# A change to a kernel

A Trainium2 kernel in raw Bass. Each change is traced through the code before it is run; then its result is given, and at the end why.

## The inputs

From the reference program:

~~~python
kernel_name = 'mk_adj_ffn_d1_adj_r2_6eced2'
~~~

The reference program's inputs, by name, type and shape:

~~~text
x: float32 [2048, 512]
adj: float32 [2048, 2048]
L0_ffn_shared_w1: float32 [1024, 512]
L0_ffn_shared_w2: float32 [512, 1024]
L0_ffn_expert_w1: float32 [8, 1024, 512]
L0_ffn_expert_w2: float32 [8, 512, 1024]
L0_ffn_router_w: float32 [8, 512]
L0_ffn_ln_gamma: float32 [512]
L0_ffn_ln_beta: float32 [512]
~~~

## The kernel

This version passes the check below. Parts that the changes do not touch are left out, as marked.

~~~python
from contextlib import ExitStack
import concourse.bass as bass
from concourse import mybir
ALU = mybir.AluOpType
ACT = mybir.ActivationFunctionType
F32 = mybir.dt.float32
F16 = mybir.dt.float16
BF16 = mybir.dt.bfloat16
I32 = mybir.dt.int32
I16 = mybir.dt.int16
AX_X = mybir.AxisListType.X
ds = bass.ds
P = 128
N = 2048
D = 512
F = 1024
E = 8
UNITS = E + 1
NT = N // P
DB = D // P
FB = F // P
EPS = 1e-5
QMIN = 1e-5
Z_GROUPS = [(0, 8, (0, 1, 2, 3, 4, 5, 6, 7)), (8, 4, (0, 1, 2, 3)), (12, 4, (0, 1, 4, 5))]
Y_GROUPS = [(0, 6), (6, 6), (12, 4)]
G0_COLS = Z_GROUPS[0][1] * P
REST = N - G0_COLS
UNROLL = 4
A_SCALE = 256.0
U_SCALE = 16.0
CHUNK = 1024
CHUNKS = UNITS * F * D // (P * CHUNK)
ROUNDS = 4
ROUND_STEPS = 2 * NT // ROUNDS
EARLY = 6
EARLY_W1 = 2
EARLY0 = CHUNKS - ROUNDS * EARLY
MACROS = 12
STEPS = len(Y_GROUPS) * NT // MACROS
IDLE = 8
MIXED = 4
ROUTED_TILES = N // P + E - 1
TILES = NT + ROUTED_TILES
BASE_W = D + 1
RING = 6
AHEAD = RING - 1
PAD = N
ROUTE_TILE = 12
def build(nc, x, adj, adj_t, w1, w2, router_t, gamma, beta, out):
    with ExitStack() as ctx:
        def sb(name, shape, dt):
            return ctx.enter_context(nc.sbuf_tensor(name, shape, dt))
        def sem(name):
            return ctx.enter_context(nc.semaphore(name))
        x1_dram = nc.dram_tensor("x1_scratch", [N, D], F32, kind="Internal").ap()
        h_dram = nc.dram_tensor("h_scratch", [N + P, 2 * D], F16, kind="Internal").ap()
        base_dram = nc.dram_tensor("base_scratch", [N + P, BASE_W], F32, kind="Internal").ap()
        s2_dram = nc.dram_tensor("s2_scratch", [UNITS, D], F32, kind="Internal").ap()
# ... lines 59 to 62 left out
        HALF = REST // 2
# ... lines 64 to 66 left out
        a_in = region[:, o:o + 4 * 2 * N].bitcast(F32).rearrange("p (b n) -> p b n", b=4); o += 8 * N
        t_in = region[:, o:o + 2 * 2 * N].bitcast(F32).rearrange("p (b n) -> p b n", b=2)
# ... lines 69 to 71 left out
        xhat = zreg[:, :].bitcast(F32).rearrange("p (t d) -> p t d", t=NT)
# ... lines 73 to 79 left out
        HL = Y_GROUPS[0][1] * P
# ... lines 81 to 93 left out
        SLOTS = 4
# ... lines 95 to 98 left out
        part = [work[:, 0:2 * HALF], work[:, 2 * HALF:4 * HALF], hb[:, 0, :], hb[:, 1, :]]
        part = [v.rearrange("p (h n) -> p h n", h=2) for v in part]
# ... lines 101 to 107 left out
        mv4 = sb("mv4", [P, UNROLL, 2], F32)
        r4 = sb("r4", [P, 4, UNROLL], F32)
# ... lines 110 to 113 left out
        power = sb("power", [P, UNROLL], F32)
# ... lines 115 to 126 left out
        def late(shape, dt=F32):
            n = 1
            for v in shape:
                n *= v
            words = n if dt != F16 else n // 2
            v = zf[:, taken[0]:taken[0] + words]
            taken[0] += words
            v = v.bitcast(dt) if dt != F32 else v
            return v.rearrange("p (a b) -> p a b", a=shape[0]) if len(shape) == 2 else v
# ... lines 136 to 163 left out
        before = sb("before", [P, E, E], F32)
        unit = sb("unit", [1, TILES], I32)
        bank = [ctx.enter_context(nc.psum_tensor(f"bank{i}", [P, 512], F32)) for i in range(8)]
# ... lines 167 to 175 left out
        x_in = [sem("x_in0"), sem("x_in1")]
        small_in = sem("small_in")
        a_loaded = [sem(f"a_loaded{i}") for i in range(4)]
        t_loaded = [sem(f"t_loaded{i}") for i in range(2)]
# ... lines 180 to 182 left out
        xh_seq = sem("xh_seq")
        xab_ok = sem("xab_ok")
        nm_ok = sem("nm_ok")
        xv_ok = sem("xv_ok")
        xr_ok = sem("xr_ok")
        xc_ok = sem("xc_ok")
        xn_ok = sem("xn_ok")
        sum_ok = sem("sum_ok")
        rest_ok = sem("rest_ok")
        shi_ok = sem("shi_ok")
        slo_ok = sem("slo_ok")
        deg_seq = sem("deg_seq")
        deg_ok = sem("deg_ok")
        deg_root = sem("deg_root")
        dinv_ok = sem("dinv_ok")
        uhi_ok = sem("uhi_ok")
# ... lines 199 to 270 left out
        adj_j = adj.rearrange("(j p) n -> j p n", p=P)
        adjt_j = adj_t.rearrange("(j p) n -> j p n", p=P)
        x_t = x.rearrange("(t p) d -> p t d", p=P)
# ... lines 274 to 276 left out
        XOPS = 2 * UNROLL
        LN_OPS = 3
        WOPS = 3
        EARLY_CHUNKS = ROUNDS * EARLY + 2 * EARLY_W1
        SHARED_CHUNKS = EARLY_CHUNKS + 4 * STEPS
        S2_FROM = (CHUNKS - 32, 0, 0)
        def slot_count(n, b):
            return (n - b) * 8
        def early_count(rnd):
            return EARLY if rnd < 2 else EARLY + EARLY_W1
        def early(rnd, s):
            if isinstance(rnd, int) and rnd < 2:
                return EARLY * rnd + s, 2, EARLY0 + EARLY * rnd + s
            q = 2 * EARLY + (EARLY + EARLY_W1) * (rnd - 2) + s
            return (q, 1, EARLY_W1 * (rnd - 2) + s) if s < EARLY_W1 else (q, 2, EARLY0 + EARLY * rnd + s - EARLY_W1)
        def early_at(q):
            rnd = 0
            while q >= early_count(rnd):
                q -= early_count(rnd)
                rnd += 1
            return early(rnd, q)
        def by_dma(q):
            return isinstance(q, int) and q < EARLY_CHUNKS and q % 2 == 1
        def turn_count(q):
            return q // 2 + 1 if isinstance(q, int) and q < EARLY_CHUNKS else q + 1 - EARLY_CHUNKS // 2
        def turn_bank(q, b):
            return q // 2 % 2 if isinstance(q, int) and q < EARLY_CHUNKS else b
        def later(g, m, s):
            q = EARLY_CHUNKS + STEPS * m + s
            if s == STEPS - 1:
                return q, 2, m
            if isinstance(m, int) and m == MIXED and s == STEPS - 2:
                return q, 2, EARLY0 - 1
            before = m <= MIXED if isinstance(m, int) else g == 0
            return q, 1, (2 * EARLY_W1 if before else 2 * EARLY_W1 - 1) + (STEPS - 1) * m + s
        block = ctx.enter_context(nc.Block())
        @block.sync
        def _(sp):
            def load_a(j, s, first):
                if not first:
                    sp.wait_ge(slo_ok, j - 3)
                sp.dma_start(a_in[:, s, :], adj_j[ds(j, 1), :, :].rearrange("a p n -> (a p) n")).then_inc(a_loaded[s], 16)
                if not (first and s < 2):
                    sp.wait_ge(rest_ok, j - 1)
                sp.dma_start(t_in[:, s % 2, :], adjt_j[ds(j, 1), :, :].rearrange("a p n -> (a p) n")
                             ).then_inc(t_loaded[s % 2], 16)
            load_a(0, 0, True)
            sp.dma_start(xhat[:, 0:UNROLL, :], x_t[:, 0:UNROLL, :]).then_inc(x_in[0], 16)
            def load_x(batch):
                sp.dma_start(xhat[:, ds(UNROLL * batch, UNROLL), :], x_t[:, ds(UNROLL * batch, UNROLL), :]
                             ).then_inc(x_in[1], 16)
            load_a(1, 1, True)
            load_x(1)
            for s in range(2, UNROLL):
                load_a(s, s, True)
            with sp.Fori(1, NT // UNROLL - 1) as i:
                for s in range(UNROLL):
                    load_a(UNROLL * i + s, s, False)
                    if s == 0:
                        load_x(i + 1)
            for s in range(UNROLL):
                load_a(NT - UNROLL + s, s, False)
            sp.dma_start(gb[:, 0, :], gamma.rearrange("(a d) -> a d", a=1).to_broadcast([P, D])).then_inc(small_in, 16)
            sp.dma_start(gb[:, 1, :], beta.rearrange("(a d) -> a d", a=1).to_broadcast([P, D])).then_inc(small_in, 16)
            sp.dma_start(rt[:, :, :], router_t.rearrange("(b p) e -> p b e", p=P)).then_inc(small_in, 16)
            def turn(q):
                q, kind, c = early_at(q)
                dst = (w1t if kind == 1 else w2t)[:, ds(c * CHUNK, CHUNK)]
                sp.wait_ge(tern_ok, q + 1)
                sp.dma_start(dst.bitcast(I16).rearrange("p (k r) -> p k r", r=P), steps16[:, q % 2, :], transpose=True
                             ).then_inc(turned, 16)
            def load_early(rnd, s):
                q, kind, c = early(rnd, s)
                if q >= 3:
                    sp.wait_ge(tern_ok, q - 2)
                    if by_dma(q - 3):
                        turn(q - 3)
                if kind == 1:
                    sp.dma_start(raw_early[q % 3].rearrange("p (a d) -> p a d", a=2),
                                 w1_c[c, :, :, :]).then_inc(early_loaded[q % 3], 16)
                else:
                    sp.dma_start(raw_early[q % 3], w2_c[c, :, :]).then_inc(early_loaded[q % 3], 16)
            def load_w(chunk, b):
                q, kind, c = chunk
                sp.wait_ge(tern_ok, q - 1)
                if kind == 1:
                    sp.dma_start(raw[:, b, :].rearrange("p (a d) -> p a d", a=2),
                                 w1_c[ds(c, 1), :, :, :].rearrange("c p b d -> (c p) b d")).then_inc(raw_loaded[b], 16)
                else:
                    sp.dma_start(raw[:, b, :], w2_c[ds(c, 1), :, :].rearrange("c p f -> (c p) f")
                                 ).then_inc(raw_loaded[b], 16)
# ... lines 368 to 370 left out
            def macro(g, m, first):
# ... lines 372 to 385 left out
                if g == 0:
                    if first:
                        sp.wait_ge(z_acc, 3)
                    sp.dma_start(xg_r[:, ds(3 * m, 3), :], x_t[:, ds(3 * m, 3), :]).then_inc(xg_in, 16)
            sp.wait_ge(z_acc, 1)
            def columns_of(n):
                return ht[n % RING].rearrange("p (k t) -> p k t", t=P)
            def load_shared(n):
                if n >= RING:
                    sp.wait_ge(m1_ok, n - RING + 1)
                    sp.wait_ge(r_ok, n - RING + 1)
                elif n >= 4:
                    sp.wait_ge(tr_ok, 2 * CHUNKS - EARLY_CHUNKS // 2)
                else:
                    sp.wait_ge(p2_step, 2 * NT + 2 * n + 2)
                sp.wait_ge(h_stored[n % 2], 16 * (n // 2) + 16)
                sp.dma_start(columns_of(n), h_dram[n * P:(n + 1) * P, :], transpose=True).then_inc(ht_in[n % RING], 16)
            def load_routed(n):
                sp.wait_ge(hrow_got[n % SLOTS], 16 * ((n - NT) // SLOTS) + 16)
                sp.wait_ge(m1_ok, n - RING + 1)
                sp.dma_start(columns_of(n), hslot[n % SLOTS], transpose=True).then_inc(ht_in[n % RING], 16)
# ... lines 407 to 434 left out
            def load_scale(n, b):
                u = sp.value_load(unit[0:1, ds(n, 1)], min_val=0, max_val=UNITS - 1)
                sp.wait_ge(y_ok, n - 1)
                sp.dma_start(s2bc[:, b, :], s2_dram[ds(u, 1), :].to_broadcast([P, D])).then_inc(s2_in[b], 16)
# ... lines 439 to 446 left out
        def _(pool):
            def pool_wait(s, value):
                pool.wait_ge(s, value)
                pool.sem_inc(pool_waits, 1)
            nc.gpsimd.memset(ident[:], 0.0).then_inc(const0, 1)
            nc.gpsimd.memset(ident2[:], 0.0).then_inc(const0, 1)
            nc.gpsimd.memset(ones[:], 1.0).then_inc(const0, 1)
            nc.gpsimd.memset(before[:, :, :], 1.0).then_inc(const0, 1)
            nc.gpsimd.memset(s2[:, :], 0.0).then_inc(const0, 1)
            pool.wait_ge(const0, 5)
            nc.gpsimd.affine_select(out=ident[:], in_=ident[:], compare_op=ALU.not_equal, fill=1.0, base=0,
                                    pattern=[[-1, P]], channel_multiplier=1).then_inc(consts, 1)
            nc.gpsimd.affine_select(out=ident2[:], in_=ident2[:], compare_op=ALU.not_equal, fill=2.0 * A_SCALE,
                                    base=0, pattern=[[-1, P]], channel_multiplier=1).then_inc(consts, 1)
            nc.gpsimd.affine_select(out=tri[:], in_=ones[:], compare_op=ALU.is_gt, fill=0.0, base=0,
                                    pattern=[[1, P]], channel_multiplier=-1).then_inc(consts, 1)
            nc.gpsimd.memset(unit[:, 0:NT], 0).then_inc(consts, 1)
            nc.gpsimd.memset(power[:, :], -0.5).then_inc(consts, 1)
            nc.gpsimd.affine_select(out=before[:, :, :], in_=before[:, :, :], compare_op=ALU.is_gt, fill=0.0, base=0,
                                    pattern=[[1, E], [-1, E]], channel_multiplier=0).then_inc(consts, 1)
            nc.gpsimd.iota(first_of[:, :], pattern=[[-1, E]], base=E, channel_multiplier=0,
                           allow_small_or_imprecise_dtypes=True).then_inc(consts, 1)
            pool.wait_ge(consts, 7)
            def x_root(batch):
                pool.wait_ge(xv_ok, batch + 1)
                nc.gpsimd.tensor_tensor(r4[:, 1, :], r4[:, 0, :], power[:, :], ALU.pow).then_inc(xr_ok, 1)
            def degree_root(j, b):
                pool.wait_ge(deg_ok, j + 1)
                nc.gpsimd.tensor_tensor(dv[:, b, 3:4], dv[:, b, 2:3], power[:, 0:1], ALU.pow).then_inc(deg_root, 1)
            degree_root(0, 0)
            x_root(0)
            with pool.Fori(0, NT // UNROLL - 1) as i:
                for s in range(UNROLL):
                    degree_root(UNROLL * i + s + 1, (s + 1) % 2)
                x_root(i + 1)
            for s in range(UNROLL - 1):
                degree_root(NT - UNROLL + s + 1, (s + 1) % 2)
            def norm_pair(t, alone=False):
                for r in range(2):
                    pool.wait_ge(ln_var, t + r + 1)
                    nc.gpsimd.tensor_tensor(rb[:, :, 1], rb[:, :, 0], power[:, 0:2], ALU.pow).then_inc(ln_root, 1)
                for b in range(2):
                    pool.wait_ge(ln_normed, t + b + 1)
                    nc.gpsimd.tensor_tensor(xb[:, b, :], xb[:, b, :], gb[:, 0, :], ALU.mult).then_inc(h_seq, 1)
                    pool.wait_ge(h_seq, t + b + 1)
                    nc.gpsimd.tensor_tensor(xb[:, b, :], xb[:, b, :], gb[:, 1, :], ALU.add).then_inc(h_ok, 1)
                for b in range(2):
                    if alone:
                        pool.wait_ge(h_ok, t + b + 1)
                        pool.wait_ge(h_stored[b], slot_count(t + b, b))
                        nc.gpsimd.tensor_copy(hb[:, b, 0:D], xb[:, b, :]).then_inc(hhi_ok, 1)
                    pool.wait_ge(hhi_ok, t + b + 1)
                    nc.gpsimd.tensor_tensor(hb[:, b, D:2 * D], xb[:, b, :], hb[:, b, 0:D],
                                            ALU.subtract).then_inc(hlo_ok, 1)
                for b in range(2):
                    pool_wait(hlo_ok, t + b + 1)
                    pool.dma_start(h_dram[ds((t + b) * P, P), :], hb[:, b, :]).then_inc(h_stored[b], 16)
            pool.wait_ge(small_in, 48)
            with pool.Fori(0, Y_GROUPS[2][0] // 2) as i:
                norm_pair(2 * i)
            norm_pair(12, True)
            norm_pair(14, True)
            pool.wait_ge(hlo_ok, NT)
            for b in range(2):
                pool.wait_ge(h_stored[b], 16 * NT // 2)
            nc.gpsimd.memset(zero_row, 0.0).then_inc(zero_ok, 1)
            pool.wait_ge(zero_ok, 1)
            pool.dma_start(h_dram[N:N + P, :], zero_row[:, 0:D].bitcast(F16)).then_inc(pads_stored, 16)
            pool.dma_start(base_dram[N:N + P, :], zero_row).then_inc(pads_stored, 16)
            nc.gpsimd.iota(tile_no, pattern=[[1, ROUTED_TILES]], base=0, channel_multiplier=0,
                           allow_small_or_imprecise_dtypes=True).then_inc(route_consts, 1)
            nc.gpsimd.iota(tok_pad, pattern=[[P, NT]], base=-PAD, channel_multiplier=1,
                           allow_small_or_imprecise_dtypes=True).then_inc(route_consts, 1)
            pool.wait_ge(tr_ok, 2 * CHUNKS - EARLY_CHUNKS // 2)
            nc.gpsimd.iota(lane_no, pattern=[[1, P], [0, NT]], base=0, channel_multiplier=0,
                           allow_small_or_imprecise_dtypes=True).then_inc(route_consts, 1)
            pool.wait_ge(pads_stored, 32)
            pool.wait_ge(lst_ok, 1)
            def tokens(n):
                return bass.IndirectOffsetOnAxis(ap=lst[:, n - NT:n - NT + 1], axis=0)
            def gather_h(n):
                if n >= NT + SLOTS:
                    pool_wait(ht_in[(n - SLOTS) % RING], 16 * ((n - SLOTS) // RING) + 16)
                pool.indirect_dma_start(out=hslot[n % SLOTS], out_offset=None, in_=h_dram,
                                        in_offset=tokens(n)).then_inc(hrow_got[n % SLOTS], 16)
            def gather_base(n):
                pool.indirect_dma_start(out=base_t[:, n % 2, :], out_offset=None, in_=base_dram,
                                        in_offset=tokens(n)).then_inc(base_got[n % 2], 16)
            def scatter(n):
                pool_wait(y_ok, n + 1)
                pool.indirect_dma_start(out=out, out_offset=tokens(n), in_=o_t[:, n % 2, :], in_offset=None,
                                        bounds_check=N - 1, oob_is_err=False).then_inc(out_stored[n % 2], 16)
            for n in range(NT, NT + SLOTS):
                gather_h(n)
            pool.wait_ge(gate_stored, 16)
            for b in range(2):
                pool_wait(y_stored[b], 16 * NT // 2)
# ... lines 544 to 552 left out
            for b in range(2):
                pool.wait_ge(out_stored[b], 16 * ((ROUTED_TILES + 1 - b) // 2))
        @block.scalar
        def _(act):
            def high_s(j, b, first):
                act.wait_ge(sum_ok, j + 1)
                if not first:
                    act.wait_ge(p1_step, j - 1)
                    act.wait_ge(slo_ok, j - 1)
                nc.scalar.activation(hl_z[:, b % 2, 0, :], a_in[:, b, 0:G0_COLS], ACT.Copy, scale=A_SCALE).then_inc(shi_ok, 1)
            def high_u(i, s):
                j = UNROLL * i + s
                xj = xhat[:, ds(j, 1), :].rearrange("p a d -> p (a d)")
                act.wait_ge(xc_ok, i + 1)
                nc.scalar.activation(xj, xj, ACT.Identity, bias=r4[:, 3, s:s + 1], scale=r4[:, 2, s:s + 1]).then_inc(xn_ok, 1)
                act.wait_ge(dinv_ok, j + 1)
                act.wait_ge(xn_ok, j + 1)
                nc.scalar.activation(u_hi[:, ds(j * D, D)], xj, ACT.Copy, scale=dinv[:, ds(j, 1)]).then_inc(uhi_ok, 1)
            def x_moment(batch, k):
                s = k % UNROLL
                n = 2 * UNROLL * (batch - 1) + k
                if k == 0:
                    act.wait_ge(x_in[1], 16 * batch)
                if not (isinstance(batch, int) and batch == 1 and k == 0):
                    act.wait_ge(xab_ok, n)
                xt = xhat[:, ds(UNROLL * batch + s, 1), :].rearrange("p a d -> p (a d)")
                if k < UNROLL:
                    nc.scalar.activation(junk[:, :], xt, ACT.Copy, accum_out=xsum[:, 0, s:s + 1]).then_inc(xab_ok, 1)
                else:
                    act.wait_ge(nm_ok, batch + 1)
                    nc.scalar.activation(junk[:, :], xt, ACT.Square, bias=mv4[:, s, 0:1],
                                         accum_out=xsum[:, 1, s:s + 1]).then_inc(xab_ok, 1)
            BEFORE = {3: (6, 7)}
            AFTER = {0: (0, 1, 2), 1: (3,), 2: (4, 5)}
            def stream_round(i, last):
                for s in range(UNROLL):
                    if not last:
                        for k in BEFORE.get(s, ()):
                            x_moment(i + 1, k)
                    high_s(UNROLL * i + s, s, isinstance(i, int) and i == 0 and s < 2)
                    high_u(i, s)
                    if not last:
                        for k in AFTER.get(s, ()):
                            x_moment(i + 1, k)
            for i in range(NT // UNROLL):
                stream_round(i, i == NT // UNROLL - 1)
            def part_high(k):
                if k < 2:
                    act.wait_ge(rest_ok, NT)
                    act.wait_ge(p1_step, NT - 1)
                elif k >= 4:
                    act.wait_ge(rest_step, k - 3)
                nc.scalar.activation(part[k % 4][:, 0, :], kept[:, k // NT, k % NT, :], ACT.Copy,
                                     scale=A_SCALE).then_inc(parthi_ok, 1)
            def z_high(g):
                t0, count, banks = Z_GROUPS[g]
                act.wait_ge(z_acc, g + 1)
                for k in range(count):
                    nc.scalar.activation(z_hi[:, t0 + k, :], acc[banks[k]], ACT.Copy,
                                         scale=dinvz[:, t0 + k:t0 + k + 1]).then_inc(zhi_ok, 1)
            def sums(chunk, b, src, first=False):
                q, kind, c = chunk
                if not first:
                    act.wait_ge(tern_ok, q - 1)
                for a in range(2):
                    if not (isinstance(q, int) and q == 0 and a == 0):
                        act.wait_ge(abs_ok, 2 * q + a)
                    nc.scalar.activation(junk[:, :], src[:, a * D:(a + 1) * D], ACT.Abs,
                                         accum_out=asum[:, b, a:a + 1]).then_inc(abs_ok, 1)
            def store_w(chunk, b):
                q, kind, c = chunk
                dst = (w1t if kind == 1 else w2t)[:, ds(c * CHUNK, CHUNK)]
                if by_dma(q):
                    act.wait_ge(turned, 16 * (q // 2) + 16)
                    nc.scalar.activation(dst, dst.bitcast(I16), ACT.Sign).then_inc(wt_ok, 1)
                    return
                act.wait_ge(tr_ok, turn_count(q))
                nc.scalar.activation(dst, pst16[turn_bank(q, b)], ACT.Sign).then_inc(wt_ok, 1)
# ... lines 631 to 634 left out
            LAG = 3
# ... lines 636 to 690 left out
            def h_high(t, b):
                act.wait_ge(h_ok, t + 1)
                if not (isinstance(t, int) and t < 2):
                    act.wait_ge(h_stored[b], slot_count(t, b))
                nc.scalar.activation(hb[:, b, 0:D], xb[:, b, :], ACT.Copy).then_inc(hhi_ok, 1)
            def store_x1(g, xg):
                t0, count = Y_GROUPS[g]
                for k in range(0, count, 2):
                    act.wait_ge(x1_ok, t0 + k + 2)
                    act.dma_start(x1_t[:, t0 + k:t0 + k + 2, :], xg[:, k:k + 2, :]).then_inc(x1_stored, 16)
            s2_rows = s2_dram.rearrange("u (c k r) -> k (u c) r", k=4, r=32)
            def store_s2(part, c0, c1, base):
                act.wait_ge(s2t_ok, part + 1)
                for k in range(4):
                    act.dma_start(s2_rows[k, c0:c1, :], s2t[32 * k + c0 - base:32 * k + c1 - base, :]
                                  ).then_inc(s2_stored[part], 16)
            store_w(early(ROUNDS - 1, early_count(ROUNDS - 1) - LAG), (EARLY_CHUNKS - LAG) % 2)
            act.wait_ge(rest_step, 2 * NT - 2)
# ... lines 709 to 731 left out
            def tile(n, b, lead):
                for half in range(2):
                    act.wait_ge(pre_ok, 2 * n + half + 1)
                    if lead >= 1:
                        act.wait_ge(h1lo_ok, 2 * n + half - 1)
                    cols = slice(half * 512, half * 512 + 512)
                    nc.scalar.activation(h1[:, cols], pre[:, cols], ACT.Silu).then_inc(h1_ok, 1)
                    if lead >= 2:
                        act.wait_ge(m2_ok, n - 1)
                    if lead == 1:
                        act.wait_ge(ln_seq, 5 * 12 + 6)
                        act.wait_ge(x1_stored, 16 * NT // 2)
                    act.wait_ge(h1_ok, 2 * n + half + 1)
                    nc.scalar.activation(h1hl[:, b, 0, cols], h1[:, cols], ACT.Copy, scale=U_SCALE).then_inc(h1hi_ok, 1)
            def shared_store(n, b):
                act.wait_ge(y_ok, n + 1)
                act.dma_start(base_dram[ds(n * P, P), 0:D], base_t[:, b, 0:D]).then_inc(y_stored[b], 16)
            def store_gate():
                act.wait_ge(gate_ok, 1)
                act.dma_start(base_dram[0:N, D:D + 1].rearrange("(t p) a -> p (t a)", p=P), gate,
                              allow_slow_non_contiguous=True).then_inc(gate_stored, 16)
            def next_base(n, b):
                act.wait_ge(y_stored[b], 8 * (n - b))
                act.dma_start(base_t[:, b, 0:D], x1_t[:, ds(n, 1), :].rearrange("p a d -> p (a d)")
                              ).then_inc(base_in[b], 16)
            def shared_tile(n, r):
                tile(n, r % 2, min(n, 2) if isinstance(n, int) else 2)
                if not (isinstance(n, int) and n < 2):
                    next_base(n, r % 2)
                if not (isinstance(n, int) and n == 0):
                    shared_store(n - 1, (r + 1) % 2)
# ... lines 763 to 782 left out
        def _(dve):
            def chained(ins, s, value):
                ins.then_inc(s, 1)
                dve.wait_ge(s, value)
            dve.wait_ge(consts, 7)
            def x_stats(batch, s):
                t = UNROLL * batch + s
                chained(nc.vector.bn_stats(st4[:, s, :], xhat[:, ds(t, 1), :].rearrange("p a d -> p (a d)")),
                        xh_seq, XOPS * batch + 2 * s + 1)
                dve.sem_inc(dve_waits, 1)
                nc.vector.bn_aggr(mv4[:, s, :], st4[:, s, :]).then_inc(xh_seq, 1)
            def x_first():
                dve.wait_ge(xh_seq, XOPS)
                nc.vector.tensor_scalar(r4[:, 0, :], mv4[:, :, 1], EPS, None, ALU.add).then_inc(xv_ok, 1)
                chained(nc.vector.tensor_scalar(mv4[:, :, 0], mv4[:, :, 0], -1.0, None, ALU.mult), nm_ok, 1)
            def x_mean(batch):
                dve.wait_ge(xab_ok, 2 * UNROLL * batch - UNROLL)
                nc.vector.tensor_scalar(mv4[:, :, 0], xsum[:, 0, :], -1.0 / D, None, ALU.mult).then_inc(nm_ok, 1)
            def x_var(batch):
                dve.wait_ge(xab_ok, 2 * UNROLL * batch)
                nc.vector.tensor_scalar(r4[:, 0, :], xsum[:, 1, :], 1.0 / D, EPS, ALU.mult, ALU.add).then_inc(xv_ok, 1)
            def x_scales(batch, first):
                dve.wait_ge(xr_ok, batch + 1)
                if not first:
                    dve.wait_ge(nm_ok, batch + 1)
                    dve.wait_ge(xn_ok, UNROLL * batch)
                nc.vector.tensor_scalar(r4[:, 2, :], r4[:, 1, :], U_SCALE, None, ALU.mult)
                nc.vector.scalar_tensor_tensor(out=r4[:, 3, :], in0=mv4[:, :, 0], scalar=U_SCALE, in1=r4[:, 1, :],
                                               op0=ALU.mult, op1=ALU.mult).then_inc(xc_ok, 1)
            def sums_of(j, s):
                b = s % 2
                dve.wait_ge(a_loaded[s], 4 * (j - s) + 16)
                dve.wait_ge(t_loaded[b], 8 * (j - b) + 16)
                nc.vector.scalar_tensor_tensor(out=a_in[:, s, 0:G0_COLS], in0=a_in[:, s, 0:G0_COLS], scalar=1.0,
                                               in1=t_in[:, b, 0:G0_COLS], op0=ALU.mult, op1=ALU.add,
                                               accum_out=rs[:, b, 0:1]).then_inc(sum_ok, 1)
                halves = lambda v: v.rearrange("p (g n) -> p g n", g=2)
                nc.vector.scalar_tensor_tensor(out=kept[:, :, ds(j, 1), :].rearrange("p g j n -> p g (j n)"),
                                               in0=halves(a_in[:, s, G0_COLS:N]), scalar=1.0,
                                               in1=halves(t_in[:, b, G0_COLS:N]), op0=ALU.mult, op1=ALU.add,
                                               accum_out=rs[:, b, 1:2]).then_inc(rest_ok, 1)
                deg, safe = dv[:, b, 1:2], dv[:, b, 2:3]
                dve.wait_ge(sum_ok, j + 1)
                dve.wait_ge(rest_ok, j + 1)
                chained(nc.vector.tensor_scalar(deg, rs[:, b, 0:1], rs[:, b, 1:2], 0.5, ALU.add, ALU.mult), deg_seq, j + 1)
                nc.vector.tensor_scalar(safe, deg, 1.0, 1e-30, ALU.add, ALU.max).then_inc(deg_ok, 1)
            def dinv_of(j, b):
                deg, root = dv[:, b, 1:2], dv[:, b, 3:4]
                dve.wait_ge(deg_root, j + 1)
                nc.vector.scalar_tensor_tensor(out=dinv[:, ds(j, 1)], in0=deg, scalar=-1.0, in1=root,
                                               op0=ALU.is_gt, op1=ALU.mult).then_inc(dinv_ok, 1)
            def lows(j, s):
                b = s % 2
                dve.wait_ge(shi_ok, j + 1)
                nc.vector.scalar_tensor_tensor(out=hl_z[:, b, 1, :], in0=a_in[:, s, 0:G0_COLS], scalar=A_SCALE,
                                               in1=hl_z[:, b, 0, :], op0=ALU.mult, op1=ALU.subtract).then_inc(slo_ok, 1)
                xj = xhat[:, ds(j, 1), :].rearrange("p a d -> p (a d)")
                dve.wait_ge(uhi_ok, j + 1)
                nc.vector.scalar_tensor_tensor(out=u_lo[:, ds(j * D, D)], in0=xj, scalar=dinv[:, ds(j, 1)],
                                               in1=u_hi[:, ds(j * D, D)], op0=ALU.mult,
                                               op1=ALU.subtract).then_inc(ulo_ok, 1)
            def stream_round(i, last):
                for s in range(UNROLL):
                    j = UNROLL * i + s
                    more = s < UNROLL - 1 or not last
                    first = isinstance(i, int) and i == 0 and s == 0
                    if first:
                        lows(j, s)
                    if more:
                        sums_of(j + 1, (s + 1) % UNROLL)
                    if not last and s == 2:
                        x_mean(i + 1)
                    if not last and s == 3:
                        x_var(i + 1)
                    if not first:
                        lows(j, s)
                    if more:
                        dinv_of(j + 1, (s + 1) % 2)
                if not last:
                    x_scales(i + 1, False)
            sums_of(0, 0)
            dve.wait_ge(x_in[0], 16)
            for s in range(UNROLL):
                x_stats(0, s)
            x_first()
            dinv_of(0, 0)
            x_scales(0, True)
            stream_round(0, False)
            with dve.Fori(1, NT // UNROLL - 1) as i:
                stream_round(i, False)
            stream_round(NT // UNROLL - 1, True)
            dve.wait_ge(dinv_ok, NT)
            nc.vector.tensor_scalar(dinvz[:, :], dinv[:, :], 0.5 / A_SCALE, None, ALU.mult).then_inc(dinvz_ok, 1)
            def part_low(k):
                dve.wait_ge(parthi_ok, k + 1)
                nc.vector.scalar_tensor_tensor(out=part[k % 4][:, 1, :], in0=kept[:, k // NT, k % NT, :],
                                               scalar=A_SCALE, in1=part[k % 4][:, 0, :], op0=ALU.mult,
                                               op1=ALU.subtract).then_inc(partlo_ok, 1)
            def z_low(g):
                t0, count, banks = Z_GROUPS[g]
                dve.wait_ge(z_acc, g + 1)
                for k in range(count):
                    dve.wait_ge(zhi_ok, t0 + k + 1)
                    nc.vector.scalar_tensor_tensor(out=z_lo[:, t0 + k, :], in0=acc[banks[k]],
                                                   scalar=dinvz[:, t0 + k:t0 + k + 1], in1=z_hi[:, t0 + k, :],
                                                   op0=ALU.mult, op1=ALU.subtract).then_inc(zlo_ok, 1)
            def ternary(chunk, b, src, first=False):
                q, kind, c = chunk
# ... lines 891 to 894 left out
                else:
                    k, width, scale, total = 1, F, s2[:, ds(c, 1)], thr[:, b, 1, 1:2]
                    nc.vector.tensor_scalar(total, asum[:, b, 0:1], asum[:, b, 1:2], None, ALU.add).then_inc(w_seq, 1)
                    n += 1
                    dve.wait_ge(w_seq, base + n)
                nc.vector.tensor_scalar(scale, total, 1.0 / width, QMIN, ALU.mult, ALU.max)
                nc.vector.tensor_scalar(thr[:, b, 0, 0:k], total, 1.0 / width, QMIN, ALU.mult, ALU.max).then_inc(w_seq, 1)
                n += 1
                dve.wait_ge(w_seq, base + n)
# ... lines 904 to 923 left out
            def early_round(rnd):
                for s in range(ROUND_STEPS):
                    k = ROUND_STEPS * rnd + s + 2
                    if k < 2 * NT:
                        part_low(k)
                    if s < early_count(rnd):
                        q = early(rnd, s)[0]
                        ternary(early(rnd, s), q % 2, raw_early[q % 3], q < 2)
# ... lines 932 to 938 left out
            early_round(3)
            def turn_s2(part, done):
                dve.wait_ge(tern_ok, done)
                if part:
                    dve.wait_ge(s2_stored[part - 1], 64)
                nc.vector.transpose(s2t[:, :], s2[:, S2_FROM[part]:S2_FROM[part] + 32]).then_inc(s2t_ok, 1)
            def norm_parts(part, t):
                if isinstance(t, int) and t >= 12:
                    x1 = [xg_z[:, t - 12 + b, :] for b in range(2)]
# ... lines 948 to 953 left out
                if part:
                    src = [xb[:, b, :] for b in range(2)]
                    dve.wait_ge(ln_root, t + part)
                    for b in range(2):
                        nc.vector.tensor_scalar(src[b], x1[b] if part == 1 else src[b], mvb[:, b, 0:1], rb[:, b, 1:2],
                                                ALU.subtract, ALU.mult).then_inc(ln_seq if part == 1 else ln_normed, 1)
                if part == 2:
                    return
# ... lines 962 to 970 left out
                dve.wait_ge(ln_seq, n + 4)
                nc.vector.tensor_scalar(rb[:, :, 0], mvb[:, :, 1], EPS, None, ALU.add).then_inc(ln_var, 1)
            def low(g, J, b):
                nc_ = Y_GROUPS[g][1] * P
                src, dst = at[:, b, 0:nc_], hl[:, b, :, 0:nc_]
                if g == 2:
                    src, dst = at_end[:, (J - 2 * NT) % 3, :], hl_end[:, (J - 2 * NT) % 3, :, :]
                dve.wait_ge(athi_ok, J + 1)
                nc.vector.scalar_tensor_tensor(out=dst[:, 1, :], in0=src, scalar=A_SCALE, in1=dst[:, 0, :],
                                               op0=ALU.mult, op1=ALU.subtract).then_inc(atlo_ok, 1)
            NORM_STEPS = {0: (), 1: (0, 1, 2), 2: (0, 2, 3)}
            def macro(g, m, norm_t=None, x1_from=None):
                for s in range(STEPS):
                    b = s % 2
                    if not (isinstance(m, int) and m == 0 and s < 2) and (s != 1 or x1_from is None):
                        low(g, STEPS * m + s, b)
                    if s == 0 and x1_from is not None:
                        x1_of_group(g - 1, x1_from)
                        low(g, STEPS * m + 1, 1)
                    if not (isinstance(m, int) and m == IDLE):
                        ternary(later(g, m - (g == 2), s), b, raw[:, b, :])
                    if norm_t is not None and s in NORM_STEPS[g]:
                        norm_parts(NORM_STEPS[g].index(s), norm_t)
            def x1_of_group(g, xg):
                t0, count = Y_GROUPS[g]
                x_rows = xg if g < 2 else raw[:, :, :].rearrange("p b (t d) -> p (b t) d", d=D)
                if g < 2:
                    dve.wait_ge(xg_in, 16 * Y_GROUPS[2][0] // 3)
                dve.wait_ge(p2_step, NT * (g + 1))
                for k in range(count):
                    if g == 2 and k % 2 == 0:
                        dve.wait_ge(xz_in[k // 2], 16)
                    nc.vector.scalar_tensor_tensor(out=xg[:, k, :], in0=acc[k], scalar=1.0 / (A_SCALE * U_SCALE),
                                                   in1=x_rows[:, k, :], op0=ALU.mult, op1=ALU.add).then_inc(x1_ok, 1)
            r_n = [0]
            def rstep(ins):
                r_n[0] += 1
                chained(ins, r_seq, r_n[0])
# ... lines 1009 to 1030 left out
            LO = 2
            def tile(n, b, shared, lead, u, between=()):
                for half in range(2):
                    dve.wait_ge(m1_ok, n + 1)
                    if lead >= 1:
                        dve.wait_ge(h1_ok, 2 * n + half - 1)
                    nc.vector.tensor_tensor(
                        pre[:, half * 512:(half + 1) * 512].rearrange("p (f t) -> p f t", f=4),
# ... lines 1039 to 1049 left out
            def route(n):
                row = lambda v: v[:, ds(n, 1), :].rearrange("p a e -> p (a e)")
                dve.wait_ge(r_ok, n + 1)
                chained(nc.vector.tensor_reduce(row(lg), ps_r[:, 0:3 * E].rearrange("p (a e) -> p e a", e=E),
                                                AX_X, ALU.add), l_seq, LO * n + 1)
                chained(nc.vector.tensor_reduce(mx[:, ds(n, 1)], row(lg), AX_X, ALU.max), l_seq, LO * n + 2)
                nc.vector.scalar_tensor_tensor(out=row(key), in0=row(lg), scalar=mx[:, ds(n, 1)], in1=first_of[:, :],
                                               op0=ALU.is_equal, op1=ALU.mult).then_inc(l_ok, 1)
# ... lines 1058 to 1076 left out
            def shared_tile(n, r, routes=(), between=()):
                lead = min(n, 2) if isinstance(n, int) else 2
                tile(n, r % 2, True, lead, 0, between)
                if not (isinstance(n, int) and n == 0):
                    output(n - 1, (r + 1) % 2, True, min(n - 1, 2) if isinstance(n, int) else 2)
                for t in routes:
                    route(t)
# ... lines 1084 to 1097 left out
            def rs_(ins):
                q[0] += 1
                chained(ins, rt_seq, q[0])
# ... lines 1101 to 1124 left out
            def mark_lanes():
                dve.wait_ge(route_consts, 3)
                nc.vector.tensor_tensor(lane_hot, lane_no, rr[:, 0:1, :].to_broadcast([P, P, NT]),
                                        ALU.is_equal).then_inc(slots_ok, 1)
# ... lines 1129 to 1142 left out
            def list_of_tokens():
                dve.wait_ge(list_ok, 1)
                nc.vector.tensor_scalar(lst, ps_list, float(PAD), None, ALU.add).then_inc(lst_ok, 1)
# ... lines 1146 to 1149 left out
            def load_unit(n):
                return dve.value_load(unit[0:1, ds(n, 1)], min_val=0, max_val=UNITS - 1)
# ... lines 1152 to 1169 left out
            def parts(dst, a_hi, a_lo, b_hi, b_lo, start):
                nc.tensor.matmul(dst, a_hi, b_hi, start=start, stop=False, skip_group_check=True)
                nc.tensor.matmul(dst, a_hi, b_lo, start=False, stop=False, skip_group_check=True)
                return nc.tensor.matmul(dst, a_lo, b_hi, start=False, stop=False, skip_group_check=True)
            def block_j(j, s, start):
                pe.wait_ge(ulo_ok, j + 1)
                for k in range(Z_GROUPS[0][1]):
                    c = slice(k * P, (k + 1) * P)
                    last = parts(acc[k], hl_z[:, s % 2, 0, c], hl_z[:, s % 2, 1, c], u_hi[:, ds(j * D, D)],
                                 u_lo[:, ds(j * D, D)], start)
                last.then_inc(p1_step, 1)
            pe.wait_ge(consts, 7)
            def add_identity(g, u, start, tiles=None, left=()):
                t0, count, banks = Z_GROUPS[g]
                for k in tiles or range(count):
                    t = t0 + k
                    if k < len(left):
                        pe.wait_ge(zlo_ok, left[k])
                    last = nc.tensor.matmul(acc[banks[k]], ident2[:, :], u[:, t * D:(t + 1) * D], start=start,
                                            stop=False, skip_group_check=True)
                return last
# ... lines 1191 to 1273 left out
            def columns_in(n):
                pe.wait_ge(ht_in[n % RING], 16 * (n // RING) + 16)
# ... lines 1276 to 1289 left out
            def logits(n):
                columns_in(n)
                if n:
                    pe.wait_ge(l_ok, n)
                for d in range(DB):
                    for h in range(2):
                        c = (h * DB + d) * P
                        last = nc.tensor.matmul(ps_r[:, 0:3 * E], ht[n % RING][:, c:c + P],
                                                r3[:, d, :, :].rearrange("p a e -> p (a e)"),
                                                start=(d == 0 and h == 0), stop=False, skip_group_check=True)
                last.then_inc(r_ok, 1)
# ... lines 1301 to 1315 left out
            def load_unit(n):
                return pe.value_load(unit[0:1, n:n + 1], min_val=0, max_val=UNITS - 1)
# ... lines 1318 to 1367 left out
def kernel(x, adj, L0_ffn_shared_w1, L0_ffn_shared_w2, L0_ffn_expert_w1, L0_ffn_expert_w2, L0_ffn_router_w,
# ... lines 1369 to 1383 left out
    args = [nc.dram_tensor(f"in_{k}", v.shape, mybir.dt.from_np(v.dtype), kind="ExternalInput").ap()
            for k, v in arrays.items()]
    out = nc.dram_tensor("out", (N, D), F32, kind="ExternalOutput").ap()
# ... lines 1387 to 1390 left out
~~~

## The check

Each version is built for the chip and then run in the instruction-level simulator with its race detector on. The run must end, and the outputs must be finite and agree with the reference within bounds. A version can fail by a data race, a semaphore race, a deadlock, NaN or inf, wrong values, a read of memory that it has not written, or a refusal by the build. The simulator fills memory that was never written with NaN and refuses most reads of bytes that still belong to an earlier tile. The race detector takes semaphore waits and drains, with what follows from them, as order. Queue order serves between TensorE's matmuls and transposes, except in the row-tile case below; on another engine it does not order a compute instruction's write after an earlier compute instruction's read, whatever the distance. It also counts as data races, when nothing orders them, two engines on one PSUM bank and 32-partition quadrant, reads included; two matmuls from different row tiles of one tiling mode into one bank and quadrant; and two Pool instructions in which different Q7 cores both read or both write the same 16 partitions, the cores being counted from each operand's start partition. A wait on an engine's compute instruction covers its earlier compute instructions. Most reads of SBUF or PSUM bytes last written under another tensor's name are refused, padding included.

## Change 1, to the kernel above

~~~diff
--- before.py
+++ after.py
@@ -189,6 +189,9 @@
         xn_ok = sem("xn_ok")
         sum_ok = sem("sum_ok")
         rest_ok = sem("rest_ok")
+        first_half = sem("first_half")
+        first_rest = sem("first_rest")
+        x_rest = sem("x_rest")
         shi_ok = sem("shi_ok")
         slo_ok = sem("slo_ok")
         deg_seq = sem("deg_seq")
@@ -320,19 +323,23 @@
                     sp.wait_ge(rest_ok, j - 1)
                 sp.dma_start(t_in[:, s % 2, :], adjt_j[ds(j, 1), :, :].rearrange("a p n -> (a p) n")
                              ).then_inc(t_loaded[s % 2], 16)
-            load_a(0, 0, True)
-            sp.dma_start(xhat[:, 0:UNROLL, :], x_t[:, 0:UNROLL, :]).then_inc(x_in[0], 16)
+            for c in (slice(0, G0_COLS), slice(G0_COLS, N)):
+                half = first_half if c.start == 0 else first_rest
+                sp.dma_start(a_in[:, 0, c], adj_j[0, :, c]).then_inc(half, 16)
+                sp.dma_start(t_in[:, 0, c], adjt_j[0, :, c]).then_inc(half, 16)
+            sp.dma_start(xhat[:, 0:1, :], x_t[:, 0:1, :]).then_inc(x_in[0], 16)
             def load_x(batch):
                 sp.dma_start(xhat[:, ds(UNROLL * batch, UNROLL), :], x_t[:, ds(UNROLL * batch, UNROLL), :]
                              ).then_inc(x_in[1], 16)
             load_a(1, 1, True)
+            sp.dma_start(xhat[:, 1:UNROLL, :], x_t[:, 1:UNROLL, :]).then_inc(x_rest, 16)
+            load_a(2, 2, True)
             load_x(1)
-            for s in range(2, UNROLL):
-                load_a(s, s, True)
+            load_a(3, 3, True)
             with sp.Fori(1, NT // UNROLL - 1) as i:
                 for s in range(UNROLL):
                     load_a(UNROLL * i + s, s, False)
-                    if s == 0:
+                    if s == 1:
                         load_x(i + 1)
             for s in range(UNROLL):
                 load_a(NT - UNROLL + s, s, False)
@@ -468,13 +475,17 @@
                            allow_small_or_imprecise_dtypes=True).then_inc(consts, 1)
             pool.wait_ge(consts, 7)
             def x_root(batch):
-                pool.wait_ge(xv_ok, batch + 1)
+                pool.wait_ge(xv_ok, batch + 2)
                 nc.gpsimd.tensor_tensor(r4[:, 1, :], r4[:, 0, :], power[:, :], ALU.pow).then_inc(xr_ok, 1)
+            def x_first_root(part, c):
+                pool.wait_ge(xv_ok, part + 1)
+                nc.gpsimd.tensor_tensor(r4[:, 1, c], r4[:, 0, c], power[:, c], ALU.pow).then_inc(xr_ok, 1)
             def degree_root(j, b):
                 pool.wait_ge(deg_ok, j + 1)
                 nc.gpsimd.tensor_tensor(dv[:, b, 3:4], dv[:, b, 2:3], power[:, 0:1], ALU.pow).then_inc(deg_root, 1)
             degree_root(0, 0)
-            x_root(0)
+            x_first_root(0, slice(0, 1))
+            x_first_root(1, slice(1, UNROLL))
             with pool.Fori(0, NT // UNROLL - 1) as i:
                 for s in range(UNROLL):
                     degree_root(UNROLL * i + s + 1, (s + 1) % 2)
@@ -563,7 +574,7 @@
             def high_u(i, s):
                 j = UNROLL * i + s
                 xj = xhat[:, ds(j, 1), :].rearrange("p a d -> p (a d)")
-                act.wait_ge(xc_ok, i + 1)
+                act.wait_ge(xc_ok, 1 if j == 0 else i + 2)
                 nc.scalar.activation(xj, xj, ACT.Identity, bias=r4[:, 3, s:s + 1], scale=r4[:, 2, s:s + 1]).then_inc(xn_ok, 1)
                 act.wait_ge(dinv_ok, j + 1)
                 act.wait_ge(xn_ok, j + 1)
@@ -579,11 +590,12 @@
                 if k < UNROLL:
                     nc.scalar.activation(junk[:, :], xt, ACT.Copy, accum_out=xsum[:, 0, s:s + 1]).then_inc(xab_ok, 1)
                 else:
-                    act.wait_ge(nm_ok, batch + 1)
+                    act.wait_ge(nm_ok, batch + 2)
                     nc.scalar.activation(junk[:, :], xt, ACT.Square, bias=mv4[:, s, 0:1],
                                          accum_out=xsum[:, 1, s:s + 1]).then_inc(xab_ok, 1)
             BEFORE = {3: (6, 7)}
             AFTER = {0: (0, 1, 2), 1: (3,), 2: (4, 5)}
+            AFTER_FIRST = {1: (0, 1), 2: (2, 3, 4, 5)}
             def stream_round(i, last):
                 for s in range(UNROLL):
                     if not last:
@@ -592,7 +604,7 @@
                     high_s(UNROLL * i + s, s, isinstance(i, int) and i == 0 and s < 2)
                     high_u(i, s)
                     if not last:
-                        for k in AFTER.get(s, ()):
+                        for k in (AFTER if i else AFTER_FIRST).get(s, ()):
                             x_moment(i + 1, k)
             for i in range(NT // UNROLL):
                 stream_round(i, i == NT // UNROLL - 1)
@@ -791,31 +803,41 @@
                         xh_seq, XOPS * batch + 2 * s + 1)
                 dve.sem_inc(dve_waits, 1)
                 nc.vector.bn_aggr(mv4[:, s, :], st4[:, s, :]).then_inc(xh_seq, 1)
-            def x_first():
-                dve.wait_ge(xh_seq, XOPS)
-                nc.vector.tensor_scalar(r4[:, 0, :], mv4[:, :, 1], EPS, None, ALU.add).then_inc(xv_ok, 1)
-                chained(nc.vector.tensor_scalar(mv4[:, :, 0], mv4[:, :, 0], -1.0, None, ALU.mult), nm_ok, 1)
+            def x_first(part, c):
+                dve.wait_ge(xh_seq, 2 * c.stop)
+                nc.vector.tensor_scalar(r4[:, 0, c], mv4[:, c, 1], EPS, None, ALU.add).then_inc(xv_ok, 1)
+                chained(nc.vector.tensor_scalar(mv4[:, c, 0], mv4[:, c, 0], -1.0, None, ALU.mult), nm_ok, part + 1)
+            def x_first_scales(part, c):
+                dve.wait_ge(xr_ok, part + 1)
+                nc.vector.tensor_scalar(r4[:, 2, c], r4[:, 1, c], U_SCALE, None, ALU.mult)
+                nc.vector.scalar_tensor_tensor(out=r4[:, 3, c], in0=mv4[:, c, 0], scalar=U_SCALE, in1=r4[:, 1, c],
+                                               op0=ALU.mult, op1=ALU.mult).then_inc(xc_ok, 1)
             def x_mean(batch):
                 dve.wait_ge(xab_ok, 2 * UNROLL * batch - UNROLL)
                 nc.vector.tensor_scalar(mv4[:, :, 0], xsum[:, 0, :], -1.0 / D, None, ALU.mult).then_inc(nm_ok, 1)
             def x_var(batch):
                 dve.wait_ge(xab_ok, 2 * UNROLL * batch)
                 nc.vector.tensor_scalar(r4[:, 0, :], xsum[:, 1, :], 1.0 / D, EPS, ALU.mult, ALU.add).then_inc(xv_ok, 1)
-            def x_scales(batch, first):
-                dve.wait_ge(xr_ok, batch + 1)
-                if not first:
-                    dve.wait_ge(nm_ok, batch + 1)
-                    dve.wait_ge(xn_ok, UNROLL * batch)
+            def x_scales(batch):
+                dve.wait_ge(xr_ok, batch + 2)
+                dve.wait_ge(nm_ok, batch + 2)
+                dve.wait_ge(xn_ok, UNROLL * batch)
                 nc.vector.tensor_scalar(r4[:, 2, :], r4[:, 1, :], U_SCALE, None, ALU.mult)
                 nc.vector.scalar_tensor_tensor(out=r4[:, 3, :], in0=mv4[:, :, 0], scalar=U_SCALE, in1=r4[:, 1, :],
                                                op0=ALU.mult, op1=ALU.mult).then_inc(xc_ok, 1)
             def sums_of(j, s):
                 b = s % 2
-                dve.wait_ge(a_loaded[s], 4 * (j - s) + 16)
-                dve.wait_ge(t_loaded[b], 8 * (j - b) + 16)
+                opening = isinstance(j, int) and j == 0
+                if opening:
+                    dve.wait_ge(first_half, 32)
+                else:
+                    dve.wait_ge(a_loaded[s], 4 * (j - s) + (16 if s else 0))
+                    dve.wait_ge(t_loaded[b], 8 * (j - b) + (16 if b else 0))
                 nc.vector.scalar_tensor_tensor(out=a_in[:, s, 0:G0_COLS], in0=a_in[:, s, 0:G0_COLS], scalar=1.0,
                                                in1=t_in[:, b, 0:G0_COLS], op0=ALU.mult, op1=ALU.add,
                                                accum_out=rs[:, b, 0:1]).then_inc(sum_ok, 1)
+                if opening:
+                    dve.wait_ge(first_rest, 32)
                 halves = lambda v: v.rearrange("p (g n) -> p g n", g=2)
                 nc.vector.scalar_tensor_tensor(out=kept[:, :, ds(j, 1), :].rearrange("p g j n -> p g (j n)"),
                                                in0=halves(a_in[:, s, G0_COLS:N]), scalar=1.0,
@@ -831,43 +853,60 @@
                 dve.wait_ge(deg_root, j + 1)
                 nc.vector.scalar_tensor_tensor(out=dinv[:, ds(j, 1)], in0=deg, scalar=-1.0, in1=root,
                                                op0=ALU.is_gt, op1=ALU.mult).then_inc(dinv_ok, 1)
-            def lows(j, s):
+            def low_s(j, s):
                 b = s % 2
                 dve.wait_ge(shi_ok, j + 1)
                 nc.vector.scalar_tensor_tensor(out=hl_z[:, b, 1, :], in0=a_in[:, s, 0:G0_COLS], scalar=A_SCALE,
                                                in1=hl_z[:, b, 0, :], op0=ALU.mult, op1=ALU.subtract).then_inc(slo_ok, 1)
+            def low_u(j):
                 xj = xhat[:, ds(j, 1), :].rearrange("p a d -> p (a d)")
                 dve.wait_ge(uhi_ok, j + 1)
                 nc.vector.scalar_tensor_tensor(out=u_lo[:, ds(j * D, D)], in0=xj, scalar=dinv[:, ds(j, 1)],
                                                in1=u_hi[:, ds(j * D, D)], op0=ALU.mult,
                                                op1=ALU.subtract).then_inc(ulo_ok, 1)
+            def stream_step(i, s, last):
+                j = UNROLL * i + s
+                more = s < UNROLL - 1 or not last
+                if more:
+                    sums_of(j + 1, (s + 1) % UNROLL)
+                if not last and s == 2:
+                    x_mean(i + 1)
+                if not last and s == 3:
+                    x_var(i + 1)
+                low_s(j, s)
+                low_u(j)
+                if more:
+                    dinv_of(j + 1, (s + 1) % 2)
             def stream_round(i, last):
                 for s in range(UNROLL):
-                    j = UNROLL * i + s
-                    more = s < UNROLL - 1 or not last
-                    first = isinstance(i, int) and i == 0 and s == 0
-                    if first:
-                        lows(j, s)
-                    if more:
-                        sums_of(j + 1, (s + 1) % UNROLL)
-                    if not last and s == 2:
-                        x_mean(i + 1)
-                    if not last and s == 3:
-                        x_var(i + 1)
-                    if not first:
-                        lows(j, s)
-                    if more:
-                        dinv_of(j + 1, (s + 1) % 2)
+                    stream_step(i, s, last)
                 if not last:
-                    x_scales(i + 1, False)
+                    x_scales(i + 1)
+            one, others = slice(0, 1), slice(1, UNROLL)
             sums_of(0, 0)
             dve.wait_ge(x_in[0], 16)
-            for s in range(UNROLL):
+            x_stats(0, 0)
+            x_first(0, one)
+            low_s(0, 0)
+            dinv_of(0, 0)
+            x_first_scales(0, one)
+            dve.wait_ge(x_rest, 16)
+            x_stats(0, 1)
+            low_u(0)
+            for s in range(2, UNROLL):
                 x_stats(0, s)
-            x_first()
-            dinv_of(0, 0)
-            x_scales(0, True)
-            stream_round(0, False)
+            x_first(1, others)
+            sums_of(1, 1)
+            x_first_scales(1, others)
+            for s in range(1, UNROLL - 1):
+                low_s(s, s)
+                dinv_of(s, s % 2)
+                low_u(s)
+                sums_of(s + 1, s + 1)
+            x_mean(1)
+            dinv_of(UNROLL - 1, 1)
+            stream_step(0, UNROLL - 1, False)
+            x_scales(1)
             with dve.Fori(1, NT // UNROLL - 1) as i:
                 stream_round(i, False)
             stream_round(NT // UNROLL - 1, True)
~~~

### Trace

1. Hunks in order.
- New semaphores `first_half`, `first_rest`, `x_rest`.
- SP: slot 0 of `a_in` and `t_in` is loaded in column halves on the new semaphores. `xhat` tile 0 goes on `x_in[0]` and tiles 1–3 on `x_rest`. `load_x(1)` comes after `load_a(2)`, and later `load_x` calls come after s==1.
- Pool: `x_root` waits for `batch + 2`; `x_first_root` runs twice on column slices of `r4`.
- ACT: `xc_ok` and `nm_ok` thresholds rise by one; `AFTER_FIRST` moves the first round's moments.
- DVE: `x_first` and `x_first_scales` are split by column. `sums_of` has new thresholds. `lows` becomes `low_s` and `low_u`. Round 0 is written out by hand.

2. Load counts. `load_a(0, 0, True)` is gone, so `a_loaded[0]` and `t_loaded[0]` lose one increment.
- `a_loaded[s], 4 * (j - s) + (16 if s else 0)`: j=1, s=1 gives 16; j=4, s=0 gives 16, the first load to slot 0 on that semaphore; j=8 gives 32.
- `t_loaded[b], 8 * (j - b) + (16 if b else 0)`: j=2 gives 16; j=4 gives 32; j=8 gives 64 (loads 2, 4, 6, 8); j=3 gives 8*2+16=32; j=15 gives 128 for eight odd loads.

All match. For j=0, `first_half` and `first_rest` each receive two 16s and are awaited at 32, which needs both DMAs in full, as the Trainium skill asks of a DMA semaphore (page "DMA: Bandwidth & Descriptors").

3. Can two in-flight loads share a semaphore and satisfy a wait early? `load_a(4)` waits `rest_ok` 3, which follows DVE's wait for t load 2. `load_a(5)` waits `slo_ok` 2, which follows the a load 1 wait.

For `x_in[1]`, `load_x(2)` is issued after `load_a(5)`, which waits `rest_ok` 4, that is `sums_of(3, 3)`. That comes after `low_u(2)`, which needs `uhi_ok` 3, and ACT reaches that increment only after `x_moment(1, 0)` with its `x_in[1]` wait. `load_x(3)` follows `load_a(9)` with `slo_ok` 6, hence `shi_ok` 6, hence `high_s(5)`, which ACT issues after `x_moment(2, 0)`. Each wait therefore precedes the next load.

4. Slot reuse by DMA. t slot 0 is rewritten by `load_a(2)` behind `rest_ok` 1, which covers both reads of j=0. a slot 0 is rewritten by `load_a(4)` behind `slo_ok` 1 (`low_s(0)`, itself after `high_s(0)` through `shi_ok`) and `rest_ok` 3. The two halves cover columns 0–1023 and 1024–2047. The first `sums_of` operation reads only the first half, and `first_rest` is awaited before the second operation.

5. DVE opening, with values.
- `sums_of(0,0)` gives `sum_ok`, `rest_ok`, `deg_seq` and `deg_ok` 1.
- `x_stats(0,0)` chains at `xh_seq` 1 and ends at 2.
- `x_first(0, one)` waits `2 * c.stop` = 2; `xv_ok` 1, `nm_ok` 1.
- `low_s(0,0)` needs `shi_ok` 1 from `high_s(0)`, which needs only `sum_ok` 1.
- `dinv_of(0,0)` needs `deg_root` 1, Pool's first such operation.
- `x_first_scales(0)` needs `xr_ok` 1, behind `xv_ok` 1; it gives `xc_ok` 1.
- `x_stats(0,1)` chains at 3, after `x_rest`.
- `low_u(0)` needs `uhi_ok` 1: `high_u(0)` waits `xc_ok` 1, `dinv_ok` 1 and `xn_ok` 1, all available.
- `x_stats` 2 and 3 chain at 5 and 7 and end at 8; `x_first(1, others)` waits 8 and gives `xv_ok` 2, `nm_ok` 2.
- `sums_of(1,1)` follows, then `x_first_scales(1)` at `xr_ok` 2 gives `xc_ok` 2.

6. Does Pool's order block? After `degree_root(0)` it runs root parts 0 and 1, then `degree_root(1)`. Part 1 needs `xv_ok` 2, which DVE posts before `sums_of(1,1)`, and nothing before it needs `deg_root` 2. `degree_root(1)` then finds `deg_ok` 2. No cycle.

7. Rest of round 0.
- s=1: `low_s(1)` at `shi_ok` 2; `dinv_of(1,1)` at `deg_root` 2; `low_u(1)` at `uhi_ok` 2 (`high_u(1)` wants `xc_ok` i+2=2); `sums_of(2,2)`.
- s=2: `high_s(2)` wants `p1_step` 1 and `slo_ok` 1; PE's `block_j(0)` needs `ulo_ok` 1, posted. Then `dinv_of(2,0)`, `low_u(2)`, `sums_of(3,3)`.
- `x_mean(1)` waits `xab_ok` 4. ACT ran k=0,1 after s=1 and k=2,3 after `high_u(2)`, whose inputs are ready. ACT's k=4 waits `nm_ok` batch+2=3, exactly what `x_mean(1)` posts.
- `dinv_of(3,1)` at `deg_root` 4. In `stream_step(0,3)`: `sums_of(4,0)`; `x_var(1)` at `xab_ok` 8 (k=6,7 precede `high_s(3)`), giving `xv_ok` 3; `low_s(3)`, `low_u(3)`; `dinv_of(4,0)` at `deg_root` 5. Pool's `x_root(1)` waits 3. `x_scales(1)` waits `xr_ok` 3, `nm_ok` 3, `xn_ok` 4, giving `xc_ok` 3, which round 1's `high_u` wants.

Generally batch k has `xv_ok`, `nm_ok`, `xr_ok` and `xc_ok` at k+2: batch 3 gives 5, and round 3 wants i+2=5.

8. Does `sums_of(2,2)` overwrite `dv[:, 0, 1:2]` while DVE's `dinv_of(0)` may still read it? Queue order does not serve there. `low_u(0)` waits `uhi_ok` 1, which ACT posts after `dinv_ok` 1, so that read is finished. `sums_of(3,3)` is likewise behind `low_u(1)`, `sums_of(4,0)` behind `low_u(2)`, and `sums_of(5,1)` behind `low_u(3)`. Pool's `degree_root(2)` overwrites `dv[:, 0, 3:4]` only after `deg_ok` 3, later on DVE than `dinv_of(0)`.

9. `x_first` lost no wait, but `x_scales(0, True)` is gone. Column conflicts on `r4`: `high_u(0)` reads column 0 of rows 2 and 3 while `x_first_scales(1)` writes columns 1–3, and Pool's part 0 touches only column 0. These are disjoint. `x_var(1)` rewrites row 0 after `xr_ok` 2 was awaited. Pool's `x_root(1)` rewrites row 1 after `xv_ok` 3, later than both readers. `x_scales(1)` rewrites rows 2 and 3 after `xn_ok` 4.

`mv4[:, :, 0]` is rewritten by `x_mean(1)` after `x_first_scales(1)` read it; `high_u(1)` waited `xc_ok` 2 and DVE waited `uhi_ok` 2, so the read has ended.

10. `hl_z` reuse: `low_s(2)` writes half 0 after `shi_ok` 3, and ACT had `p1_step` 1, so PE's reads of j=0 are over. `low_s` still precedes `low_u`, so `ulo_ok` covers both lows for PE. `xhat` tiles 1–3 are read by `bn_stats` after `x_rest` and rewritten in place only after `xc_ok` 2.

11. Legality: the `[P,1]` and `[P,3]` operands of Pool `pow` are SBUF, and `power[:, 0:1]` is already used that way. `adj_j[0, :, c]` is a `[128, 1024]` slice. Three semaphores are added, with part of the list left out. The left-out functions do not visibly take the changed names.

12. Weighing: counts, order and reuse all close. The riskiest access is `sums_of(2,2)` overwriting `dv[:, 0, :]` in the hand-written order, closed by `dve.wait_ge(uhi_ok, j + 1)` in `low_u(0)`. The forecast is a pass.

Verdict before the run: it passes the check (chance of passing: 91 in 100).

### Result

The version passed the check. It also gave the right result on a Trainium2 chip.

## Why change 1 passed

A near version failed with a semaphore race:

~~~text
SemaphoreRace: SP (I-100) increments semaphore 101:x_in1 from 16 to 32 and is not ordered after Activation (I-1492)'s wait for it >= 16, which can be met by SP (I-63) (incremented it to 16) and also by this update: on hardware the wait may pass after either.
~~~

From that version to this one:

~~~diff
--- before.py
+++ after.py
@@ -340,5 +340,5 @@
                 for s in range(UNROLL):
                     load_a(UNROLL * i + s, s, False)
-                    if s == 0:
+                    if s == 1:
                         load_x(i + 1)
             for s in range(UNROLL):
~~~

The tight place is `x_in[1]`, shared by successive `load_x` calls. ACT's first wait on it, `act.wait_ge(x_in[1], 16 * batch)` with batch 1, is for 16, so `load_x(2)`'s increment from 16 to 32 must be ordered after that wait or after `load_x(1)`'s increment.

The change delays that wait: `AFTER_FIRST` puts `x_moment(1, 0)` after `high_u(1)`. At `if s == 0:`, `load_x(2)` follows `load_a(4)`, whose last wait is `rest_ok` 3, from `sums_of(2, 2)`. DVE reaches that after `low_u(1)`, so after `uhi_ok` 2, which ACT posts before the `x_in[1]` wait. Nothing printed orders the two, or orders `load_x(2)`'s increment after `load_x(1)`'s. The message names this pair: SP's 16-to-32 increment and an Activation wait for 16.

At `if s == 1:`, `load_x(2)` follows `load_a(5)`, whose `rest_ok` 4 comes from `sums_of(3, 3)`. That is behind `low_u(2)` and `uhi_ok` 3, from `high_u(2)`, which ACT issues after the wait.

The rule behind the message: a wait must not be open to a later increment that is ordered neither after the wait nor after the increments it counted. The starting kernel also had `s == 0`, with ACT's wait one step earlier, after `high_u(0)`. Its `sums_of(2, 2)` is behind `uhi_ok` 1 only, so the printed lines do not order `load_x(2)` after that wait; order after `load_x(1)`'s increment would also protect it.

The trace in hindsight. The forecast was right, and step 3 decided it: `load_a(5)`, `rest_ok` 4, `uhi_ok` 3, then ACT's `x_in[1]` wait, the edge the near version lacks. Step 12 named the `dv` reuse as riskiest; the near run points at `x_in[1]`.

Step 4 is false in one part: "behind `slo_ok` 1 ... and `rest_ok` 3". The `a_in` DMA of `load_a(4)` is issued before that call's `rest_ok` 3 wait, which guards only the `t_in` DMA. It stands behind `slo_ok` 1, plus `rest_ok` 2 from `load_a(3)`; `slo_ok` 1 suffices, since `low_s(0)` follows `sums_of(0, 0)` on DVE.

Step 11's look at left-out functions and the semaphore total was a guess, which the pass settles for this build.

To carry over. When a consumer's wait on a semaphore shared by successive DMA loads is moved later, recheck that the next load's increment is ordered after that wait, by following the loader's own waits back to an instruction the consumer issues after it, or else after the increments that the wait counts.
